# A change to a kernel

A Trainium2 kernel in raw Bass. Each change is traced through the code before it is run; then its result is given, and at the end why.

## The inputs

From the reference program:

~~~python
kernel_name = 'mk_seq_preln_d1_jaxref_r8_6f34af'
~~~

The reference program's inputs, by name, type and shape:

~~~text
L0_attn_x: float32 [4, 512, 256]
L0_attn_W_in: float32 [256, 256]
L0_attn_b_in: float32 [256]
L0_attn_W_gx: float32 [8, 32, 16]
L0_attn_b_gx: float32 [8, 16]
L0_attn_W_ga: float32 [8, 32, 16]
L0_attn_b_ga: float32 [8, 16]
L0_attn_a_real: float32 [128]
L0_attn_a_imag: float32 [128]
L0_attn_W_out: float32 [256, 256]
L0_attn_b_out: float32 [256]
L0_ffn_gate_w: float32 [32, 256]
L0_ffn_w11: float32 [32, 128, 256]
L0_ffn_w33: float32 [32, 128, 256]
L0_ffn_w22: float32 [32, 256, 128]
L0_ffn_sw1: float32 [256, 256]
L0_ffn_sw2: float32 [256, 256]
L0_ffn_sw3: float32 [256, 256]
~~~

## The kernel

This version passes the check below.

~~~python
import concourse.bass as bass
from concourse import mybir
from concourse.alu_op_type import AluOpType as ALU
from contextlib import ExitStack
import math
def preln_recurrence_moe(nc, x, chan, w_in, gate_bd, w_out, b_out, gate_wt, experts, sw13, sw2, out):
    f32 = mybir.dt.float32
    bf16 = mybir.dt.bfloat16
    i32 = mybir.dt.int32
    u32 = mybir.dt.uint32
    ACT = mybir.ActivationFunctionType
    X = mybir.AxisListType.X
    B, SEQ, D = x.shape
    N = B * SEQ
    P = 128
    KD = D // P
    TS = SEQ // P
    NT = N // P
    E, GRP, TOPG, TOPK = 32, 8, 4, 6
    PER = E // GRP
    ROUTE_SCALE = 2.5
    EPS = 1e-5
    CAP = N + P
    PADROW = E * CAP
    ROW = D + 2
    BLOCKS = N * TOPK // P + E
    EW = KD * 2 * P + D
    SHARED_BEFORE = B // 2
    ACT_PADS = 12
    NXS = 8
    NY = 4
    SKIP = 1 << 20
    MAGIC = 1.5 * 2.0 ** 23
    TWO_PI = 6.283185
    LN2H = 0.5 * math.log(2.0)
    xt_d = x.rearrange("b (t p) d -> b p t d", p=P)
    out_d = out.rearrange("b (t p) d -> (b t) p d", p=P)
    bucket = nc.dram_tensor("bucket_rows", (E * CAP + P, ROW), f32)
    choice = nc.dram_tensor("choice_rows", (N * TOPK, D), f32)
    bucket_ap = bucket.ap()
    choice_ap = choice.ap()
    choice_t = choice_ap.rearrange("(n p k) d -> n p (k d)", p=P, k=TOPK)
    ctx = ExitStack()
    with ctx:
        def sb(name, shape, dt=f32):
            return ctx.enter_context(nc.sbuf_tensor(name, shape, dt))
        def sem(name):
            return ctx.enter_context(nc.semaphore(name))
        W = sb("expert_weights", [P, E * EW])
        UNITS = 40
        EARLY = (E * EW - UNITS * SEQ) // EW
        base = E * EW - UNITS * SEQ
        def unit(u, k=1):
            return W[:, base + u * SEQ: base + (u + k) * SEQ]
        XH = [unit(0, 2), unit(2, 2)]
        SN = [unit(4, 2), unit(6, 2)]
        CS = [unit(8, 2), unit(10, 2)]
        GX = [unit(12), unit(13)]
        RHO = [unit(14), unit(15)]
        T = [unit(16 + i) for i in range(8)]
        XNT = unit(24, 2)
        FR = unit(26, 2)
        XN = unit(28, 2)
        AB = sb("turn_abs", [P, 2 * SEQ])
        GU = unit(30, 2)
        RHO2 = unit(32)
        E2 = unit(33)
        Q = unit(34)
        W1 = unit(35)
        ZR = unit(36)
        M2 = unit(37)
        SR = unit(38)
        RR = unit(39)
        resid = sb("resid", [P, NT, D])
        XN2T = sb("xn2_t", [P, B, KD, SEQ])
        PAYS = sb("payload", [P, 2 * TS, TOPK, ROW])
        PAY = [PAYS[:, 0:TS, :, :], PAYS[:, TS:2 * TS, :, :]]
        PADT = sb("pad_rows", [P, ROW])
        w_in_s = sb("w_in_s", [P, KD, D])
        w_out_s = sb("w_out_s", [P, KD, D])
        w_out_n = sb("w_out_n", [P, D])
        bd = sb("gate_blockdiag", [P, 2, KD, P])
        sw13_s = sb("sw13_s", [P, KD, 2, D])
        sw2_s = sb("sw2_s", [P, KD, D])
        gwt_s = sb("gwt_s", [P, KD, E])
        bout_s = sb("bout_s", [P, D])
        chan_s = sb("chan_s", [P, 6])
        ident = sb("ident", [P, P])
        tri = sb("tri", [P, P], bf16)
        ones = sb("ones", [P, P], bf16)
        iota_g = sb("iota_g", [P, GRP])
        iota_e = sb("iota_e", [P, E])
        iota_p = sb("iota_p", [P, 1])
        thr = sb("thr", [P, NT])
        cb0 = sb("bucket_base", [P, E])
        cb = sb("bucket_next", [P, E])
        cst = sb("consts", [P, 4])
        ch = sb("chan_derived", [P, 10])
        st1 = sb("st1", [P, B, TS, 6])
        st2 = sb("st2", [P, B, TS, 6])
        mv1 = sb("mv1", [P, B, TS, 2])
        rs1 = sb("rs1", [P, B, 2, TS])
        mv2 = sb("mv2", [P, B, TS, 2])
        rs2 = sb("rs2", [P, B, 2, TS])
        sc = sb("scores", [P, TS, E])
        sc2 = sb("scores_tmp", [P, TS, E])
        gm = sb("group_max", [P, TS, GRP])
        gv = sb("gv", [P, TS, 8])
        gi = sb("gi", [P, TS, 8], u32)
        gif = sb("gif", [P, TS, TOPG])
        geq = sb("geq", [P, TS, GRP, TOPG])
        gmask = sb("gmask", [P, TS, GRP])
        gmm = sb("gmm", [P, TS, GRP])
        msk = sb("masked", [P, TS, E])
        ev = sb("ev", [P, TS, 8])
        ei = sb("ei", [P, TS, 8], u32)
        eif = sb("eif", [P, TS, TOPK])
        wsum = sb("wsum", [P, 2, TS])
        oh = sb("one_hot", [P, TS * TOPK, E])
        memb = sb("member", [P, TS, E], bf16)
        dpos = sb("dpos", [P, TS, E])
        dest = sb("dest", [P, 2, TS * TOPK], i32)
        destf = sb("destf", [P, TS * TOPK])
        cnt = sb("cnt", [P, 6, E])
        zero_e = sb("zero_e", [P, E])
        cmpb = oh[:].rearrange("p q e -> p (q e)")[:, 0:E * NT].rearrange("p (e n) -> p e n", n=NT)
        tabf = sb("tabf", [P, 4])
        tabs = sb("tabs", [1, 2 * P + E], i32)
        at = [TS * TOPK * ROW]
        flat = PAYS[:, :, :, :].rearrange("p t k r -> p (t k r)")
        def over_payload(n, w):
            at[0] += n * w
            return flat[:, at[0] - n * w:at[0]].rearrange("p (n w) -> p n w", w=w)
        xs = over_payload(NXS, ROW)
        xT = over_payload(2, D)
        sg = over_payload(2, P)
        hh = over_payload(2, P)
        hT = over_payload(2, P)
        yy = over_payload(NY, D)
        xs_idx = xs.bitcast(i32)
        NC = 2 * TS * TOPK * ROW // (TOPK * D)
        SHG = AB
        PS = ctx.enter_context(nc.psum_tensor("PS", [P, 8, 512], f32))
        s_x = [sem(f"x_loaded{b}") for b in range(B)]
        s_win = sem("w_in_loaded")
        s_chw = sem("channel_vectors_loaded")
        s_gatew = sem("gate_weights_loaded")
        s_small = sem("small_weights_loaded")
        s_shw = sem("shared_weights_loaded")
        s_wearly = sem("early_experts_loaded")
        s_wlate = sem("late_experts_loaded")
        s_const = sem("constants_built")
        s_bout = sem("output_bias_added")
        s_dve = sem("dve_chain")
        s_act = sem("act_chain")
        s_pool = sem("pool_chain")
        s_spin = sem("softplus_input")
        s_spout = sem("softplus_log")
        s_chan = sem("channel_constants")
        s_stats1 = sem("ln1_stats")
        s_rstd1 = sem("ln1_rstd")
        s_xn = sem("ln1_rows")
        s_xntp = sem("ln1_transposed_psum")
        s_xnt = sem("ln1_transposed")
        s_xhp = sem("projected_psum")
        s_xh = sem("projected")
        s_gp = sem("gates_psum")
        s_gates = sem("gates")
        s_rho = sem("decay_ready")
        s_turn = sem("turns_reduced")
        s_trig = sem("sines_ready")
        s_m2 = sem("z_squared_abs")
        s_zabs = sem("z_abs_ready")
        s_zt = sem("z_abs_plus_re")
        s_zroot = sem("z_root_ready")
        s_xused = sem("projection_used")
        s_prod = sem("rotated_products")
        s_outp = sem("attention_out_psum")
        s_x1 = sem("first_residual")
        s_stats2 = sem("ln2_stats")
        s_rstd2 = sem("ln2_rstd")
        s_pay = sem("ln2_rows")
        s_xn2p = sem("ln2_transposed_psum")
        s_xn2 = sem("ln2_transposed")
        s_lgp = sem("router_logits_psum")
        s_sc = sem("router_scores")
        s_memb = sem("membership")
        s_posp = sem("positions_psum")
        s_dest = sem("bucket_rows_known")
        s_rep = sem("ln2_rows_repeated")
        s_rowid = sem("output_row_ids")
        s_scat = [sem(f"rows_scattered{b}") for b in range(B)]
        s_padrow = sem("padding_rows_known")
        s_tabf = sem("block_table_columns")
        s_tabp = sem("block_table_psum")
        s_tab = sem("block_table")
        s_padt = sem("padding_tile")
        s_pad = sem("padding_written")
        s_shgp = sem("shared_gate_up_psum")
        s_shs = sem("shared_silu")
        s_shh = sem("shared_hidden")
        s_shyp = sem("shared_out_psum")
        s_resid = sem("second_residual")
        s_xs = [sem(f"block_rows{i}") for i in range(NXS)]
        s_xtp = sem("block_transposed_psum")
        s_xt = sem("block_transposed")
        s_gup = sem("block_gate_up_psum")
        s_sg = sem("block_silu")
        s_hh = sem("block_hidden")
        s_hp = sem("hidden_transposed_psum")
        s_ht = sem("hidden_transposed")
        s_yp = sem("block_out_psum")
        s_y = sem("block_out")
        s_ys = [sem(f"block_scattered{i}") for i in range(NY)]
        s_cin = [sem(f"choices_loaded{i}") for i in range(NC)]
        s_fin = sem("token_tile_summed")
        s_fin_pool = sem("token_tile_summed_pool")
        s_out = [sem(f"token_stored{i}") for i in range(4)]
        block = ctx.enter_context(nc.Block())
        class Chain:
            def __init__(self, eng, s):
                self.eng, self.s, self.n = eng, s, 0
            def add(self, ins):
                ins.then_inc(self.s, 1)
                self.n += 1
            def wait(self):
                self.eng.wait_ge(self.s, self.n)
        def at_least(eng, s, n):
            if n > 0:
                eng.wait_ge(s, n)
        def tiles(b):
            return slice(b * TS, (b + 1) * TS)
        def pad_buckets(eng, which):
            for e in which:
                row = eng.value_load(tabs[0:1, 2 * P + e:2 * P + e + 1], min_val=0, max_val=E * CAP)
                eng.dma_start(bucket_ap[bass.ds(row, P), :], PADT[:]).then_inc(s_pad, 16)
        def pool_sums(n):
            return n % 4 == 3
        def summed(eng, n):
            if pool_sums(n):
                eng.wait_ge(s_fin_pool, n // 4 + 1)
            else:
                eng.wait_ge(s_fin, n - n // 4 + 1)
        def sum_rows(eng, api, chain, n):
            add, o = api.tensor_tensor, (n % NC) * TOPK * D
            eng.wait_ge(s_cin[n % NC], 16 * (n // NC + 1))
            chain.add(add(flat[:, o:o + 3 * D], flat[:, o:o + 3 * D], flat[:, o + 3 * D:o + 6 * D], ALU.add))
            chain.wait()
            chain.add(add(flat[:, o:o + D], flat[:, o:o + D], flat[:, o + D:o + 2 * D], ALU.add))
            chain.add(add(flat[:, o + 2 * D:o + 3 * D], flat[:, o + 2 * D:o + 3 * D], resid[:, n, :], ALU.add))
            chain.wait()
            add(resid[:, n, :], flat[:, o:o + D], flat[:, o + 2 * D:o + 3 * D],
                ALU.add).then_inc(s_fin_pool if pool_sums(n) else s_fin, 1)
        @block.sync
        def _(sp):
            for b in range(B):
                sp.dma_start(resid[:, tiles(b), :], xt_d[b]).then_inc(s_x[b], 16)
                if b == 0:
                    sp.dma_start(w_in_s[:], w_in.rearrange("(k p) n -> p k n", p=P)).then_inc(s_win, 16)
            sp.dma_start(W[:, 0:EARLY * EW].rearrange("p (e w) -> p e w", w=EW), experts[:, 0:EARLY, :]).then_inc(s_wearly, 16)
            sp.dma_start(sw13_s[:], sw13).then_inc(s_shw, 16)
            sp.dma_start(sw2_s[:], sw2).then_inc(s_shw, 16)
            sp.wait_ge(s_padt, 3)
            sp.dma_start(bucket_ap[PADROW:PADROW + P, :], PADT[:]).then_inc(s_pad, 16)
            sp.wait_ge(s_outp, B)
            sp.wait_ge(s_prod, B)
            sp.wait_ge(s_zroot, B)
            sp.dma_start(W[:, EARLY * EW:].rearrange("p (e w) -> p e w", w=EW), experts[:, EARLY:, :]).then_inc(s_wlate, 16)
            sp.wait_ge(s_padrow, 1)
            pad_buckets(sp, range(ACT_PADS, E))
            sp.wait_ge(s_tab, 1)
            sp.wait_ge(s_pad, 16 * (E + 1))
            for b in range(B):
                sp.wait_ge(s_scat[b], 16 * TS * TOPK)
            def load_block(j, slot, tail_rounds):
                if tail_rounds is not None:
                    sp.wait_ge(s_ys[slot % NY], tail_rounds)
                row = sp.value_load(tabs[0:1, bass.ds(j, 1)], min_val=0, max_val=E * CAP)
                sp.dma_start(xs[:, slot, :], bucket_ap[bass.ds(row, P), :]).then_inc(s_xs[slot], 16)
            for j in range(NXS):
                load_block(j, j, None)
            with sp.Fori(NXS, BLOCKS, NXS) as i:
                for u in range(NXS):
                    load_block(i + u, u, (i - NXS) * (16 // NY) + 16 * (u // NY + 1))
            for q in range(NY):
                sp.wait_ge(s_ys[q], 16 * (BLOCKS // NY))
            for n in range(NT):
                if n >= NC:
                    summed(sp, n - NC)
                sp.dma_start(flat[:, (n % NC) * TOPK * D:(n % NC + 1) * TOPK * D], choice_t[n]).then_inc(s_cin[n % NC], 16)
        @block.gpsimd
        def _(pool):
            pch = Chain(pool, s_pool)
            pch.add(nc.gpsimd.memset(ident[:], 0.0))
            pch.add(nc.gpsimd.memset(tri[:], 1.0))
            pch.wait()
            nc.gpsimd.affine_select(out=ident[:], in_=ident[:], compare_op=ALU.not_equal, fill=1.0, base=0,
                                    pattern=[[-1, P]], channel_multiplier=1).then_inc(s_const, 1)
            nc.gpsimd.affine_select(out=tri[:], in_=tri[:], compare_op=ALU.is_gt, fill=0.0, base=0,
                                    pattern=[[1, P]], channel_multiplier=-1).then_inc(s_const, 1)
            nc.gpsimd.memset(ones[:], 1.0).then_inc(s_const, 1)
            nc.gpsimd.iota(iota_g[:], pattern=[[1, GRP]], base=0, channel_multiplier=0,
                           allow_small_or_imprecise_dtypes=True).then_inc(s_const, 1)
            nc.gpsimd.iota(iota_e[:], pattern=[[1, E]], base=0, channel_multiplier=0,
                           allow_small_or_imprecise_dtypes=True).then_inc(s_const, 1)
            nc.gpsimd.iota(iota_p[:], pattern=[[0, 1]], base=0, channel_multiplier=1,
                           allow_small_or_imprecise_dtypes=True).then_inc(s_const, 1)
            nc.gpsimd.iota(thr[:], pattern=[[P, NT]], base=0, channel_multiplier=0,
                           allow_small_or_imprecise_dtypes=True).then_inc(s_const, 1)
            nc.gpsimd.iota(cb0[:], pattern=[[CAP, E]], base=0, channel_multiplier=0,
                           allow_small_or_imprecise_dtypes=True).then_inc(s_const, 1)
            nc.gpsimd.memset(zero_e[:], 0.0).then_inc(s_const, 1)
            nc.gpsimd.memset(PADT[:, 0:D], 0.0).then_inc(s_padt, 1)
            nc.gpsimd.memset(PADT[:, D + 1:D + 2], 0.0).then_inc(s_padt, 1)
            nc.gpsimd.iota(PADT[:, D:D + 1].bitcast(i32), pattern=[[0, 1]], base=SKIP,
                           channel_multiplier=0).then_inc(s_padt, 1)
            pool.wait_ge(s_small, 48)
            for b in range(B):
                pool.wait_ge(s_xn, b + 1)
                nc.gpsimd.tensor_tensor(resid[:, tiles(b), :], resid[:, tiles(b), :],
                                        bout_s[:].unsqueeze(1).to_broadcast([P, TS, D]), ALU.add).then_inc(s_bout, 1)
            def row_ids(b):
                if b >= 2:
                    pool.wait_ge(s_scat[b - 2], 16 * TS * TOPK)
                nc.gpsimd.iota(PAY[b % 2].bitcast(i32)[:, :, :, D], pattern=[[P * TOPK, TS], [1, TOPK]], base=b * SEQ * TOPK,
                               channel_multiplier=TOPK).then_inc(s_rowid, 1)
            def scatter_rows(b):
                pool.wait_ge(s_rowid, b + 1)
                pool.wait_ge(s_rep, b + 1)
                pool.wait_ge(s_dest, b + 1)
                for t in range(TS):
                    for k in range(TOPK):
                        q = t * TOPK + k
                        nc.gpsimd.indirect_dma_start(
                            out=bucket_ap[:, :], out_offset=bass.IndirectOffsetOnAxis(ap=dest[:, b % 2, q:q + 1], axis=0),
                            in_=PAY[b % 2][:, t, k, :], in_offset=None).then_inc(s_scat[b], 16)
            row_ids(0)
            row_ids(1)
            scatter_rows(0)
            for b in range(1, B):
                scatter_rows(b)
                if b + 1 < B:
                    row_ids(b + 1)
            zero, last, last_row = (pool.alloc_register(n) for n in ("row_zero", "row_last", "row_bound"))
            pool.reg_mov(zero, 0)
            pool.reg_mov(last, N * TOPK - 1)
            def scatter(j, slot, ready):
                pool.wait_ge(s_y, ready)
                pool.reg_add(last_row, zero, last)
                nc.gpsimd.indirect_dma_start(
                    out=choice_ap[:, :], out_offset=bass.IndirectOffsetOnAxis(ap=xs_idx[:, slot, D:D + 1], axis=0),
                    in_=yy[:, slot % NY, :], in_offset=None,
                    bounds_check=last_row, oob_is_err=False).then_inc(s_ys[slot % NY], 16)
            with pool.Fori(0, BLOCKS, NXS) as i:
                for u in range(NXS):
                    scatter(i + u, u, i + u + 1)
            for n in range(NT):
                if pool_sums(n):
                    pool.wait_ge(s_resid, n // TS + 1)
                    sum_rows(pool, nc.gpsimd, pch, n)
        @block.scalar
        def _(act):
            ach = Chain(act, s_act)
            A = nc.scalar.activation
            tables = nc.scalar.preload_act_table_set
            EXP_LN, SILU = "natural_log_exp_and_others", "silu_and_others"
            def rstd(mv, rs, s_in, s_out, b):
                act.wait_ge(s_in, b + 1)
                ach.add(A(rs[:, b, 0, :], mv[:, b, :, 1], ACT.Ln, bias=cst[:, 2:3]))
                ach.wait()
                A(rs[:, b, 1, :], rs[:, b, 0, :], ACT.Exp, scale=-0.5).then_inc(s_out, 1)
            def rstd1(b):
                rstd(mv1, rs1, s_stats1, s_rstd1, b)
            def rstd2(b):
                rstd(mv2, rs2, s_stats2, s_rstd2, b)
            def ln1_transposed(b):
                act.wait_ge(s_xntp, b + 1)
                at_least(act, s_xhp, b)
                A(XNT, PS[:, 0:2, :], ACT.Copy).then_inc(s_xnt, 1)
            def projected(b):
                p = b % 2
                act.wait_ge(s_xhp, b + 1)
                at_least(act, s_xused, b - 1)
                for k in range(KD):
                    A(XH[p][:, k * SEQ:(k + 1) * SEQ], PS[:, 2 + k, :], ACT.Identity,
                      bias=chan_s[:, k:k + 1]).then_inc(s_xh, 1)
            def gates(b):
                p = b % 2
                act.wait_ge(s_gp, b + 1)
                A(GX[p], PS[:, 4, :], ACT.Sigmoid, bias=chan_s[:, 2:3]).then_inc(s_gates, 1)
                at_least(act, s_turn, b)
                A(GU[:, 0:SEQ], PS[:, 5, :], ACT.Sigmoid, bias=chan_s[:, 3:4]).then_inc(s_gates, 1)
            def decay(b):
                p = b % 2
                tables(EXP_LN)
                act.wait_ge(s_gates, 2 * b + 2)
                at_least(act, s_prod, b - 1)
                at_least(act, s_m2, b)
                if b == 0:
                    act.wait_ge(s_chan, 1)
                A(RHO[p], GU[:, 0:SEQ], ACT.Exp, scale=ch[:, 1:2]).then_inc(s_rho, 1)
                ach.add(A(RHO2, GU[:, 0:SEQ], ACT.Exp, scale=ch[:, 2:3]))
                ach.wait()
                A(E2, RHO2, ACT.Square, scale=-1.0, bias=1.0).then_inc(s_rho, 1)
            def sines(b):
                p = b % 2
                act.wait_ge(s_turn, b + 1)
                A(SN[p], FR, ACT.Sin, scale=TWO_PI)
                A(CS[p], AB[:], ACT.Sin, scale=-TWO_PI, bias=cst[:, 0:1]).then_inc(s_trig, 1)
            def zabs(b):
                act.wait_ge(s_m2, b + 1)
                ach.add(A(M2, M2, ACT.Ln, bias=cst[:, 1:2]))
                ach.wait()
                A(M2, M2, ACT.Exp, scale=0.5).then_inc(s_zabs, 1)
            def zroots(b):
                act.wait_ge(s_zt, b + 1)
                ach.add(A(M2, M2, ACT.Ln))
                ach.wait()
                A(SR, M2, ACT.Exp, scale=0.5, bias=cst[:, 3:4])
                A(RR, M2, ACT.Exp, scale=-0.5, bias=cst[:, 3:4]).then_inc(s_zroot, 1)
            def ln2_transposed(b):
                act.wait_ge(s_xn2p, b + 1)
                A(XN2T[:, b, :, :], PS[:, 0:2, :], ACT.Copy).then_inc(s_xn2, 1)
            def repeat_rows(b):
                act.wait_ge(s_pay, b + 1)
                for t in range(TS):
                    ins = A(PAY[b % 2][:, t, 1:TOPK, 0:D],
                            PAY[b % 2][:, t, 0, 0:D].unsqueeze(1).to_broadcast([P, TOPK - 1, D]), ACT.Copy)
                ins.then_inc(s_rep, 1)
            def scores(b):
                act.wait_ge(s_lgp, b + 1)
                at_least(act, s_memb, b)
                ach.add(A(sc2[:], PS[:, 2, 0:TS * E].rearrange("p (t e) -> p t e", e=E), ACT.Exp, scale=-1.0))
                ach.wait()
                ach.add(A(sc2[:], sc2[:], ACT.Ln, bias=1.0))
                ach.wait()
                A(sc[:, :, :], sc2[:], ACT.Exp, scale=-1.0).then_inc(s_sc, 1)
            act.dma_start(chan_s[:], chan).then_inc(s_chw, 16)
            act.dma_start(bd[:], gate_bd).then_inc(s_gatew, 16)
            act.dma_start(bout_s[:], b_out.partition_broadcast(P)).then_inc(s_small, 16)
            act.dma_start(w_out_s[:], w_out.rearrange("(k p) n -> p k n", p=P)).then_inc(s_small, 16)
            act.dma_start(gwt_s[:], gate_wt).then_inc(s_small, 16)
            tables(EXP_LN)
            act.wait_ge(s_spin, 1)
            ach.add(A(ch[:, 4:5], ch[:, 3:4], ACT.Exp, scale=-1.0))
            ach.wait()
            A(ch[:, 5:6], ch[:, 4:5], ACT.Ln, bias=1.0).then_inc(s_spout, 1)
            for stage, b in (
                    (rstd1, 0), (rstd1, 1), (ln1_transposed, 0), (rstd1, 2), (rstd1, 3), (projected, 0), (ln1_transposed, 1),
                    (gates, 0), (decay, 0), (projected, 1), (sines, 0), (tables, EXP_LN), (zabs, 0), (zroots, 0),
                    (gates, 1), (decay, 1), (sines, 1), (ln1_transposed, 2), (projected, 2), (gates, 2), (decay, 2),
                    (zabs, 1), (zroots, 1), (rstd2, 0), (sines, 2), (tables, EXP_LN), (ln2_transposed, 0), (scores, 0),
                    (repeat_rows, 0), (zabs, 2), (zroots, 2), (ln1_transposed, 3), (rstd2, 1), (projected, 3), (ln2_transposed, 1),
                    (scores, 1), (gates, 3), (decay, 3), (sines, 3), (repeat_rows, 1), (tables, EXP_LN), (zabs, 3), (zroots, 3),
                    (rstd2, 2), (ln2_transposed, 2), (scores, 2), (repeat_rows, 2),
                    (rstd2, 3), (ln2_transposed, 3), (scores, 3), (repeat_rows, 3)):
                stage(b)
            def shared(b):
                act.wait_ge(s_shgp, b + 1)
                at_least(act, s_shyp, b)
                A(SHG[:].rearrange("p (h n) -> p h n", h=KD), PS[:, 2:4, :], ACT.Silu).then_inc(s_shs, 1)
            def silu(j, r):
                act.wait_ge(s_gup, j + 1)
                if not isinstance(j, int) or j >= 2:
                    act.wait_ge(s_hh, j - 1)
                A(sg[:, r, :], PS[:, 2 + r, 0:P], ACT.Silu).then_inc(s_sg, 1)
            def hidden_t(j, r):
                act.wait_ge(s_hp, j + 1)
                if not isinstance(j, int) or j >= 2:
                    act.wait_ge(s_yp, j - 1)
                A(hT[:, r, :], PS[:, 4 + r, 0:P], ACT.Copy).then_inc(s_ht, 1)
            def rows_t(j, r):
                act.wait_ge(s_xtp, j + 1)
                if not isinstance(j, int) or j >= 2:
                    act.wait_ge(s_gup, j - 1)
                A(xT[:, r, :], PS[:, r, 0:D], ACT.Copy).then_inc(s_xt, 1)
            tables(SILU)
            act.wait_ge(s_padt, 3)
            act.wait_ge(s_padrow, 1)
            pad_buckets(act, range(ACT_PADS))
            for b in range(SHARED_BEFORE):
                shared(b)
            def step(s, u):
                if not isinstance(s, int) or 2 <= s <= BLOCKS + 1:
                    silu(s - 2, u % 2)
                if not isinstance(s, int) or 3 <= s <= BLOCKS + 2:
                    hidden_t(s - 3, (u - 3) % 2)
                if not isinstance(s, int) or s < BLOCKS:
                    rows_t(s, u % 2)
            for s in range(NXS):
                step(s, s)
            with act.Fori(NXS, BLOCKS, NXS) as i:
                for u in range(NXS):
                    step(i + u, u)
            for s in range(BLOCKS, BLOCKS + 4):
                step(s, s)
            for b in range(SHARED_BEFORE, B):
                shared(b)
            for n in range(NT):
                summed(act, n)
                act.dma_start(out_d[n], resid[:, n, :]).then_inc(s_out[n % 4], 16)
            for q in range(4):
                act.wait_ge(s_out[q], 16 * (NT // 4))
        @block.vector
        def _(dve):
            c = Chain(dve, s_dve)
            V = nc.vector
            TT, TSC, STT = V.tensor_tensor, V.tensor_scalar, V.scalar_tensor_tensor
            M, AD, SU = ALU.mult, ALU.add, ALU.subtract
            def stats(src, b, st, mv, s_out):
                for t in range(TS):
                    c.add(V.bn_stats(st[:, b, t, :], src[:, b * TS + t, :]))
                c.wait()
                for t in range(TS):
                    ins = V.bn_aggr(mv[:, b, t, :], st[:, b, t, :])
                ins.then_inc(s_out, 1)
            def ln1_stats(b):
                dve.wait_ge(s_x[b], 16)
                stats(resid, b, st1, mv1, s_stats1)
            def ln1_rows(b):
                dve.wait_ge(s_rstd1, b + 1)
                at_least(dve, s_xntp, b)
                for t in range(TS):
                    ins = TSC(XN[:, t * D:(t + 1) * D], resid[:, b * TS + t, :], mv1[:, b, t, 0:1], rs1[:, b, 1, t:t + 1], SU, M)
                ins.then_inc(s_xn, 1)
            def turns(b):
                dve.wait_ge(s_gates, 2 * b + 2)
                at_least(dve, s_trig, b)
                c.add(V.tensor_tensor_scan(GU[:, SEQ:], GU[:, 0:SEQ], GU[:, 0:SEQ], 0.0, AD, ALU.bypass))
                c.wait()
                c.add(TSC(AB[:], GU, ch[:, 0:1], MAGIC, M, AD))
                c.wait()
                c.add(TSC(AB[:], AB[:], MAGIC, None, SU))
                c.wait()
                c.add(STT(FR, GU, ch[:, 0:1], AB[:], M, SU))
                c.wait()
                TSC(AB[:].bitcast(i32), FR.bitcast(i32), 0x7FFFFFFF, None, ALU.bitwise_and).then_inc(s_turn, 1)
            def z_parts(b):
                p = b % 2
                s, co = SN[p][:, 0:SEQ], CS[p][:, 0:SEQ]
                dve.wait_ge(s_trig, b + 1)
                dve.wait_ge(s_rho, 2 * b + 2)
                c.add(STT(Q, s, 2.0, RHO2, M, M))
                c.wait()
                c.add(TT(W1, Q, s, M))
                c.add(TT(Q, Q, co, M))
                dve.wait_ge(s_dve, c.n - 1)
                c.add(STT(ZR, W1, 1.0, RHO2, AD, SU))
                STT(M2, W1, 2.0, E2, M, AD).then_inc(s_m2, 1)
            def z_sum(b):
                dve.wait_ge(s_zabs, b + 1)
                c.wait()
                c.add(TT(M2, M2, ZR, AD))
                c.wait()
                TSC(M2, M2, 1e-30, None, ALU.max).then_inc(s_zt, 1)
            def gate_input(b):
                p = b % 2
                dve.wait_ge(s_zroot, b + 1)
                dve.wait_ge(s_xh, 2 * b + 2)
                at_least(dve, s_outp, b)
                c.add(TT(Q, Q, RR, M))
                c.add(TT(T[0], XH[p][:, 0:SEQ], GX[p], M))
                ins = TT(T[1], XH[p][:, SEQ:], GX[p], M)
                ins.then_inc(s_xused, 1)
                c.wait()
                c.add(TT(T[2], T[0], SR, M))
                c.add(TT(T[5], T[0], Q, M))
                dve.wait_ge(s_xused, b + 1)
                c.add(TT(T[3], T[1], Q, M))
                c.add(TT(T[4], T[1], SR, M))
                dve.wait_ge(s_dve, c.n - 1)
                c.add(TT(T[2], T[2], T[3], AD))
                dve.wait_ge(s_dve, c.n - 1)
                c.add(TT(T[4], T[4], T[5], SU))
            def rotate_back(b):
                p = b % 2
                s, co = SN[p][:, SEQ:], CS[p][:, SEQ:]
                c.wait()
                c.add(TT(T[0], T[2], co, M))
                c.add(TT(T[1], T[4], s, M))
                c.add(TT(T[3], T[4], co, M))
                c.add(TT(T[5], T[2], s, M))
                dve.wait_ge(s_dve, c.n - 2)
                c.add(TT(T[0], T[0], T[1], AD))
                dve.wait_ge(s_dve, c.n - 1)
                c.add(TT(T[3], T[3], T[5], SU))
            def scan_rotate(b):
                p = b % 2
                s, co = SN[p][:, SEQ:], CS[p][:, SEQ:]
                c.wait()
                c.add(V.tensor_tensor_scan(T[6], RHO[p], T[0], 0.0, M, AD))
                c.add(V.tensor_tensor_scan(T[7], RHO[p], T[3], 0.0, M, AD))
                dve.wait_ge(s_dve, c.n - 1)
                TT(T[1], T[6], co, M)
                TT(T[4], T[6], s, M)
                c.wait()
                TT(T[2], T[7], s, M)
                TT(T[5], T[7], co, M).then_inc(s_prod, 1)
            def residual1(b):
                dve.wait_ge(s_outp, b + 1)
                dve.wait_ge(s_bout, b + 1)
                TT(resid[:, tiles(b), :], resid[:, tiles(b), :],
                   PS[:, 6:8, :].rearrange("p a (c d) -> p (a c) d", d=D), AD).then_inc(s_x1, 1)
                dve.wait_ge(s_x1, b + 1)
                stats(resid, b, st2, mv2, s_stats2)
            def ln2_rows(b):
                dve.wait_ge(s_rstd2, b + 1)
                if b >= 2:
                    dve.wait_ge(s_scat[b - 2], 16 * TS * TOPK)
                for t in range(TS):
                    ins = TSC(PAY[b % 2][:, t, 0, 0:D], resid[:, b * TS + t, :],
                              mv2[:, b, t, 0:1], rs2[:, b, 1, t:t + 1], SU, M)
                ins.then_inc(s_pay, 1)
            def choose(b):
                dve.wait_ge(s_sc, b + 1)
                c.add(V.tensor_reduce(gm[:], sc[:, :, :].rearrange("p t (g m) -> p t g m", m=PER), X, ALU.max))
                c.wait()
                for t in range(TS):
                    c.add(V.max(gv[:, t, :], gm[:, t, :]))
                c.wait()
                for t in range(TS):
                    c.add(V.max_index(gi[:, t, :], gv[:, t, :], gm[:, t, :]))
                c.wait()
                c.add(V.tensor_copy(gif[:], gi[:, :, 0:TOPG]))
                c.wait()
                for t in range(TS):
                    c.add(TT(geq[:, t, :, :], iota_g[:].unsqueeze(2).to_broadcast([P, GRP, TOPG]),
                             gif[:, t, :].unsqueeze(1).to_broadcast([P, GRP, TOPG]), ALU.is_equal))
                c.wait()
                c.add(V.tensor_reduce(gmask[:], geq[:], X, ALU.max))
                c.wait()
                c.add(TSC(gmm[:], gmask[:], 1.0, None, SU))
                tg = TS * GRP
                c.add(TT(msk[:].rearrange("p t (g m) -> p (t g) m", m=PER), sc[:].rearrange("p t (g m) -> p (t g) m", m=PER),
                         gmask[:].rearrange("p t g -> p (t g)").unsqueeze(2).to_broadcast([P, tg, PER]), M))
                c.wait()
                c.add(TT(msk[:].rearrange("p t (g m) -> p (t g) m", m=PER), msk[:].rearrange("p t (g m) -> p (t g) m", m=PER),
                         gmm[:].rearrange("p t g -> p (t g)").unsqueeze(2).to_broadcast([P, tg, PER]), AD))
                c.wait()
                for t in range(TS):
                    c.add(V.max(ev[:, t, :], msk[:, t, :]))
                c.wait()
                for t in range(TS):
                    c.add(V.max_index(ei[:, t, :], ev[:, t, :], msk[:, t, :]))
                c.add(V.tensor_reduce(wsum[:, 0, :], ev[:, :, 0:TOPK], X, AD))
                c.wait()
                c.add(V.tensor_copy(eif[:], ei[:, :, 0:TOPK]))
                c.add(V.reciprocal(wsum[:, 1, :], wsum[:, 0, :]))
                dve.wait_ge(s_dve, c.n - 1)
                c.add(TT(oh[:], iota_e[:].unsqueeze(1).to_broadcast([P, TS * TOPK, E]),
                         eif[:].rearrange("p t k -> p (t k)").unsqueeze(2).to_broadcast([P, TS * TOPK, E]), ALU.is_equal))
                c.wait()
                V.tensor_reduce(memb[:], oh[:].rearrange("p (t k) e -> p t e k", k=TOPK), X, ALU.max).then_inc(s_memb, 1)
                c.add(STT(PAY[b % 2][:, :, :, D + 1], ev[:, :, 0:TOPK], ROUTE_SCALE,
                          wsum[:, 1, :].unsqueeze(2).to_broadcast([P, TS, TOPK]), M, M))
            def places(b):
                dve.wait_ge(s_posp, b + 1)
                if b == 0:
                    c.add(V.tensor_copy(cb[:], cb0[:]))
                c.wait()
                c.add(TT(dpos[:], PS[:, 3, 0:TS * E].rearrange("p (t e) -> p t e", e=E),
                         cb[:].unsqueeze(1).to_broadcast([P, TS, E]), AD))
                c.wait()
                c.add(TT(cb[:], cb[:], PS[:, 3, TS * E:TS * E + E], AD))
                for t in range(TS):
                    c.add(TT(oh[:, t * TOPK:(t + 1) * TOPK, :], oh[:, t * TOPK:(t + 1) * TOPK, :],
                             dpos[:, t, :].unsqueeze(1).to_broadcast([P, TOPK, E]), M))
                c.wait()
                c.add(V.tensor_reduce(destf[:], oh[:], X, AD))
                c.wait()
                V.tensor_copy(dest[:, b % 2, :], destf[:]).then_inc(s_dest, 1)
            V.memset(cst[:, 0:1], math.pi / 2)
            V.memset(cst[:, 1:2], 1e-37)
            V.memset(cst[:, 2:3], EPS)
            V.memset(cst[:, 3:4], -LN2H)
            dve.wait_ge(s_chw, 16)
            TSC(ch[:, 3:4].bitcast(i32), chan_s[:, 4:5].bitcast(i32), 0x7FFFFFFF, None, ALU.bitwise_and).then_inc(s_spin, 1)
            TSC(ch[:, 0:1], chan_s[:, 5:6], 1.0 / (2 * math.pi), None, M)
            c.add(TSC(ch[:, 7:8], chan_s[:, 4:5], 0.0, None, ALU.max))
            ln1_stats(0)
            dve.wait_ge(s_spout, 1)
            c.add(TT(ch[:, 6:7], ch[:, 7:8], ch[:, 5:6], AD))
            c.wait()
            TSC(ch[:, 1:2], ch[:, 6:7], -8.0, None, M)
            TSC(ch[:, 2:3], ch[:, 6:7], -16.0, None, M).then_inc(s_chan, 1)
            ln1_stats(1)
            ln1_rows(0)
            ln1_stats(2)
            ln1_stats(3)
            dve.wait_ge(s_small, 48)
            TSC(w_out_n[:], w_out_s[:, 0, :], -1.0, None, M).then_inc(s_chan, 1)
            dve.wait_ge(s_const, 9)
            for stage, b in (
                    (ln1_rows, 1), (turns, 0), (ln1_rows, 2), (z_parts, 0), (z_sum, 0), (gate_input, 0),
                    (turns, 1), (rotate_back, 0), (scan_rotate, 0), (z_parts, 1), (z_sum, 1), (turns, 2), (residual1, 0),
                    (gate_input, 1), (ln1_rows, 3), (ln2_rows, 0), (rotate_back, 1), (scan_rotate, 1), (z_parts, 2), (choose, 0),
                    (z_sum, 2), (residual1, 1), (places, 0), (gate_input, 2), (ln2_rows, 1), (rotate_back, 2),
                    (scan_rotate, 2), (turns, 3), (choose, 1), (z_parts, 3), (places, 1), (z_sum, 3), (residual1, 2),
                    (gate_input, 3), (ln2_rows, 2), (rotate_back, 3), (scan_rotate, 3), (choose, 2),
                    (places, 2), (residual1, 3), (ln2_rows, 3), (choose, 3), (places, 3)):
                stage(b)
            CN, CBK, CUM, LE, TMP = 0, 1, 2, 3, 4
            c.wait()
            V.tensor_copy(tabs[0:1, 2 * P:2 * P + E], cb[0:1, :]).then_inc(s_padrow, 1)
            c.add(TT(cnt[:, CN, :], cb[:], cb0[:], SU))
            c.wait()
            c.add(TT(cmpb, cnt[:, CN, :].unsqueeze(2).to_broadcast([P, E, NT]),
                     thr[:].unsqueeze(1).to_broadcast([P, E, NT]), ALU.is_gt))
            c.wait()
            c.add(V.tensor_reduce(cnt[:, CBK, :], cmpb, X, AD))
            c.wait()
            c.add(V.tensor_tensor_scan(cnt[:, CUM, :], cnt[:, CBK, :], zero_e[:], 0.0, AD, AD))
            c.wait()
            c.add(TSC(cnt[:, LE, :], cnt[:, CUM, :], iota_p[:, 0:1], None, ALU.is_le))
            c.wait()
            c.add(TT(cnt[:, TMP, :], cnt[:, LE, :], cnt[:, CBK, :], M))
            c.add(V.tensor_reduce(tabf[:, 0:1], cnt[:, LE, :], X, AD))
            c.wait()
            c.add(V.tensor_reduce(tabf[:, 1:2], cnt[:, TMP, :], X, AD))
            c.wait()
            c.add(TT(tabf[:, 1:2], iota_p[:], tabf[:, 1:2], SU))
            c.wait()
            c.add(TSC(tabf[:, 1:2], tabf[:, 1:2], float(P), None, M))
            c.wait()
            c.add(STT(tabf[:, 2:3], tabf[:, 0:1], float(CAP), tabf[:, 1:2], M, AD))
            c.wait()
            TSC(tabf[:, 2:3], tabf[:, 2:3], float(PADROW), None, ALU.min).then_inc(s_tabf, 1)
            TSC(tabf[:, 3:4], tabf[:, 0:1], float(E - 1), float(EW), ALU.min, M).then_inc(s_tabf, 1)
            dve.wait_ge(s_tabp, 1)
            V.tensor_copy(tabs[0:1, 0:2 * P], PS[0:1, 0, 0:2 * P]).then_inc(s_tab, 1)
            def shared_hidden(b):
                dve.wait_ge(s_shs, b + 1)
                TT(SHG[:].rearrange("p (h n) -> p h n", h=KD), SHG[:].rearrange("p (h n) -> p h n", h=KD),
                   PS[:, 4:6, :], M).then_inc(s_shh, 1)
            def shared_out(b):
                dve.wait_ge(s_shyp, b + 1)
                TT(resid[:, tiles(b), :], resid[:, tiles(b), :],
                   PS[:, 6:8, :].rearrange("p a (c d) -> p (a c) d", d=D), AD).then_inc(s_resid, 1)
            for b in range(SHARED_BEFORE):
                shared_hidden(b)
                shared_out(b)
            def hidden(j, r, slot):
                dve.wait_ge(s_sg, j + 1)
                if not isinstance(j, int) or j >= 2:
                    dve.wait_ge(s_hp, j - 1)
                STT(hh[:, r, :], sg[:, r, :], xs[:, slot, D + 1:D + 2], PS[:, 2 + r, P:2 * P], M, M).then_inc(s_hh, 1)
            def block_out(j, r, slot, scattered):
                dve.wait_ge(s_yp, j + 1)
                if scattered is not None:
                    dve.wait_ge(s_ys[slot], scattered)
                V.tensor_copy(yy[:, slot, :], PS[:, 6 + r, 0:D]).then_inc(s_y, 1)
            def step(s, u):
                fixed = isinstance(s, int)
                if not fixed or 2 <= s <= BLOCKS + 1:
                    hidden(s - 2, u % 2, (u - 2) % NXS)
                if not fixed or 4 <= s:
                    j = s - 4
                    if fixed:
                        scattered = 16 * (j // NY) if j >= NY else None
                    else:
                        scattered = (s - u) * (16 // NY) + 16 * ((u - 4) // NY)
                    block_out(j, u % 2, (u - 4) % NY, scattered)
            for s in range(NXS):
                step(s, s)
            with dve.Fori(NXS, BLOCKS, NXS) as i:
                for u in range(NXS):
                    step(i + u, u)
            for s in range(BLOCKS, BLOCKS + 4):
                step(s, s)
            for n in range(NT):
                late = n // TS + SHARED_BEFORE
                if n % TS == 0 and late < B:
                    shared_hidden(late)
                if not pool_sums(n):
                    sum_rows(dve, V, c, n)
                if n % TS == TS - 1 and late < B:
                    shared_out(late)
        @block.tensor
        def _(pe):
            mm = nc.tensor.matmul
            def ln1_transpose(b):
                pe.wait_ge(s_xn, b + 1)
                at_least(pe, s_xnt, b)
                at_least(pe, s_xn2, b - 2)
                for t in range(TS):
                    for k in range(KD):
                        ins = nc.tensor.transpose(PS[:, k, t * P:(t + 1) * P], XN[:, t * D + k * P:t * D + (k + 1) * P], ident[:])
                ins.then_inc(s_xntp, 1)
            def project(b):
                pe.wait_ge(s_xnt, b + 1)
                at_least(pe, s_xh, 2 * b)
                at_least(pe, s_dest, b - 2)
                at_least(pe, s_sc, b - 2)
                for m in range(KD):
                    for k in range(KD):
                        ins = mm(PS[:, 2 + m, :], w_in_s[:, k, m * P:(m + 1) * P], XNT[:, k * SEQ:(k + 1) * SEQ],
                                 start=(k == 0), stop=(k == KD - 1))
                ins.then_inc(s_xhp, 1)
            def gate(b):
                pe.wait_ge(s_xh, 2 * b + 2)
                at_least(pe, s_gates, 2 * b)
                for g in range(2):
                    for k in range(KD):
                        ins = mm(PS[:, 4 + g, :], bd[:, g, k, :], XH[b % 2][:, k * SEQ:(k + 1) * SEQ],
                                 start=(k == 0), stop=(k == KD - 1))
                ins.then_inc(s_gp, 1)
            def ln2_transpose(b):
                pe.wait_ge(s_pay, b + 1)
                pe.wait_ge(s_xnt, min(b + 3, B))
                at_least(pe, s_xn2, b)
                for t in range(TS):
                    for k in range(KD):
                        ins = nc.tensor.transpose(PS[:, k, t * P:(t + 1) * P], PAY[b % 2][:, t, 0, k * P:(k + 1) * P], ident[:])
                ins.then_inc(s_xn2p, 1)
            def logits(b):
                pe.wait_ge(s_xn2, b + 1)
                pe.wait_ge(s_xh, 2 * min(b + 3, B))
                at_least(pe, s_sc, b)
                for t in range(TS):
                    for k in range(KD):
                        ins = mm(PS[:, 2, t * E:(t + 1) * E], XN2T[:, b, k, t * P:(t + 1) * P], gwt_s[:, k, :],
                                 start=(k == 0), stop=(k == KD - 1))
                ins.then_inc(s_lgp, 1)
            def out_project(b):
                pe.wait_ge(s_prod, b + 1)
                at_least(pe, s_x1, b)
                parts = ((T[1], w_out_s[:, 0, :]), (T[2], w_out_n[:]), (T[4], w_out_s[:, 1, :]), (T[5], w_out_s[:, 1, :]))
                for t in range(TS):
                    for n, (h, w) in enumerate(parts):
                        ins = mm(PS[:, 6 + t // 2, (t % 2) * D:(t % 2 + 1) * D], h[:, t * P:(t + 1) * P], w,
                                 start=(n == 0), stop=(n == len(parts) - 1))
                ins.then_inc(s_outp, 1)
            def positions(b):
                pe.wait_ge(s_memb, b + 1)
                at_least(pe, s_dest, b)
                for t in range(TS):
                    for v in range(t + 1):
                        mm(PS[:, 3, t * E:(t + 1) * E], (tri if v == t else ones)[:], memb[:, v, :], start=(v == 0), stop=(v == t))
                for v in range(TS):
                    ins = mm(PS[:, 3, TS * E:TS * E + E], ones[:], memb[:, v, :], start=(v == 0), stop=(v == TS - 1))
                ins.then_inc(s_posp, 1)
            pe.wait_ge(s_const, 1)
            pe.wait_ge(s_win, 16)
            ln1_transpose(0)
            project(0)
            ln1_transpose(1)
            pe.wait_ge(s_gatew, 16)
            gate(0)
            project(1)
            gate(1)
            pe.wait_ge(s_const, 9)
            pe.wait_ge(s_small, 48)
            pe.wait_ge(s_chan, 2)
            for stage, b in (
                    (ln1_transpose, 2), (project, 2), (gate, 2), (out_project, 0), (ln2_transpose, 0), (logits, 0),
                    (out_project, 1), (ln1_transpose, 3), (positions, 0), (project, 3), (ln2_transpose, 1), (gate, 3), (logits, 1),
                    (out_project, 2), (positions, 1), (ln2_transpose, 2), (logits, 2),
                    (out_project, 3), (positions, 2), (ln2_transpose, 3), (logits, 3), (positions, 3)):
                stage(b)
            pe.wait_ge(s_tabf, 2)
            mm(PS[0:1, 0, 0:P], tabf[:, 2:3], ident[:], start=True, stop=True)
            mm(PS[0:1, 0, P:2 * P], tabf[:, 3:4], ident[:], start=True, stop=True).then_inc(s_tabp, 1)
            def shared(b):
                pe.wait_ge(s_dest, B)
                at_least(pe, s_shh, b)
                for h in range(KD):
                    for g in range(2):
                        for k in range(KD):
                            ins = mm(PS[:, 2 + 2 * g + h, :], sw13_s[:, k, g, h * P:(h + 1) * P], XN2T[:, b, k, :],
                                     start=(k == 0), stop=(k == KD - 1))
                ins.then_inc(s_shgp, 1)
                pe.wait_ge(s_shh, b + 1)
                at_least(pe, s_resid, b)
                for t in range(TS):
                    for h in range(KD):
                        ins = mm(PS[:, 6 + t // 2, (t % 2) * D:(t % 2 + 1) * D], SHG[:, h * SEQ + t * P:h * SEQ + (t + 1) * P],
                                 sw2_s[:, h, :], start=(h == 0), stop=(h == KD - 1))
                ins.then_inc(s_shyp, 1)
            pe.wait_ge(s_shw, 32)
            for b in range(SHARED_BEFORE):
                shared(b)
            pe.wait_ge(s_resid, SHARED_BEFORE)
            pe.wait_ge(s_tab, 1)
            pe.wait_ge(s_wearly, 16)
            pe.wait_ge(s_wlate, 16)
            def expert_of(j):
                reg = pe.alloc_register()
                pe.reg_load(reg, tabs[0:1, bass.ds(j + P, 1)])
                return pe.snap(reg, donate=True, min_val=0, max_val=(E - 1) * EW)
            def rows_t(j, r, slot, loads):
                pe.wait_ge(s_xs[slot], loads)
                for k in range(KD):
                    ins = nc.tensor.transpose(PS[:, r, k * P:(k + 1) * P], xs[:, slot, k * P:(k + 1) * P], ident[:])
                ins.then_inc(s_xtp, 1)
            def gate_up(j, r, w):
                pe.wait_ge(s_xt, j + 1)
                for k in range(KD):
                    ins = mm(PS[:, 2 + r, 0:2 * P], xT[:, r, k * P:(k + 1) * P], W[:, bass.ds(w + k * 2 * P, 2 * P)],
                             start=(k == 0), stop=(k == KD - 1))
                ins.then_inc(s_gup, 1)
            def hidden_t(j, r):
                pe.wait_ge(s_hh, j + 1)
                nc.tensor.transpose(PS[:, 4 + r, 0:P], hh[:, r, :], ident[:]).then_inc(s_hp, 1)
            def down(j, r, w):
                pe.wait_ge(s_ht, j + 1)
                if not isinstance(j, int) or j >= 2:
                    pe.wait_ge(s_y, j - 1)
                mm(PS[:, 6 + r, 0:D], hT[:, r, :], W[:, bass.ds(w + KD * 2 * P, D)], start=True, stop=True).then_inc(s_yp, 1)
            def step(s, u, at):
                fixed = isinstance(s, int)
                if not fixed or 2 <= s <= BLOCKS + 1:
                    gate_up(s - 2, u % 2, at[u] if u in at else expert_of(s - 2))
                if not fixed or 4 <= s:
                    down(s - 4, u % 2, at[u - 2] if u - 2 in at else expert_of(s - 4))
                if not fixed or 3 <= s <= BLOCKS + 2:
                    hidden_t(s - 3, (u - 3) % 2)
                if not fixed or s < BLOCKS:
                    loads = 16 * (s // NXS + 1) if fixed else (s - u) * (16 // NXS) + 16
                    rows_t(s, u % 2, u % NXS, loads)
                if not fixed or 1 <= s <= BLOCKS:
                    at[u + 1] = expert_of(s - 1)
            at = {}
            for s in range(NXS):
                step(s, s, at)
            with pe.Fori(NXS, BLOCKS, NXS) as i:
                at = {}
                for u in range(NXS):
                    step(i + u, u, at)
            at = {}
            for s in range(BLOCKS, BLOCKS + 4):
                step(s, s, at)
            pe.wait_ge(s_y, BLOCKS)
            for b in range(SHARED_BEFORE, B):
                shared(b)
_LAUNCH = ["x", "chan", "w_in", "gate_bd", "w_out", "b_out", "gate_wt", "experts", "sw13", "sw2"]
def kernel(**inputs):
    import numpy as _np
    import concourse.bacc as _bacc
    from concourse import mybir as _mybir
    from concourse.bass_utils import run_bass_kernel_spmd as _run
    a = {k: _np.asarray(v) for k, v in inputs.items()}
    P = 128
    chan = _np.stack([a["L0_attn_b_in"][:P], a["L0_attn_b_in"][P:], a["L0_attn_b_gx"].reshape(P), a["L0_attn_b_ga"].reshape(P),
                      a["L0_attn_a_real"], a["L0_attn_a_imag"]], axis=1)
    E, F, D = a["L0_ffn_w11"].shape
    K = D // P
    w13 = _np.stack([a["L0_ffn_w11"], a["L0_ffn_w33"]])
    w13 = w13.reshape(2, E, F, K, P).transpose(4, 1, 3, 0, 2).reshape(P, E, K * 2 * F)
    w2 = a["L0_ffn_w22"].transpose(2, 0, 1)
    sw13 = _np.stack([a["L0_ffn_sw1"], a["L0_ffn_sw3"]])
    sw13 = sw13.reshape(2, sw13.shape[1], K, P).transpose(3, 2, 0, 1)
    sw2 = a["L0_ffn_sw2"].T.reshape(K, P, D).transpose(1, 0, 2)
    H, GI, GO = a["L0_attn_W_gx"].shape
    bd = _np.zeros((P, 2, K, P), a["L0_attn_W_gx"].dtype)
    for g, name in enumerate(("L0_attn_W_gx", "L0_attn_W_ga")):
        for h in range(H):
            k, r = divmod(h * GI, P)
            bd[r:r + GI, g, k, h * GO:(h + 1) * GO] = a[name][h]
    laid = dict(x=a["L0_attn_x"], chan=chan, w_in=a["L0_attn_W_in"], gate_bd=bd,
                w_out=a["L0_attn_W_out"], b_out=a["L0_attn_b_out"],
                gate_wt=a["L0_ffn_gate_w"].T.reshape(K, P, E).transpose(1, 0, 2),
                experts=_np.concatenate([w13, w2], axis=2), sw13=sw13, sw2=sw2)
    nc = _bacc.Bacc("TRN2", target_bir_lowering=False, num_devices=1)
    arrays, args = {}, []
    for name in _LAUNCH:
        v = _np.ascontiguousarray(laid[name])
        arrays[f"in_{name}"] = v
        args.append(nc.dram_tensor(f"in_{name}", v.shape, _mybir.dt.from_np(v.dtype), kind="ExternalInput").ap())
    shape = a["L0_attn_x"].shape
    args.append(nc.dram_tensor("out_0", shape, _mybir.dt.float32, kind="ExternalOutput").ap())
    preln_recurrence_moe(nc, *args)
    r = _run(nc, [arrays], core_ids=[0])
    return r.results[0]["out_0"]
~~~

## The check

Each version is built for the chip and then run in the instruction-level simulator with its race detector on. The run must end, and the outputs must be finite and agree with the reference within bounds. A version can fail by a data race, a semaphore race, a deadlock, NaN or inf, wrong values, a read of memory that it has not written, or a refusal by the build. The simulator fills memory that was never written with NaN and refuses most reads of bytes that still belong to an earlier tile.

## Change 1, to the kernel above

~~~diff
--- before.py
+++ after.py
@@ -461,18 +461,12 @@
                 A(SHG[:].rearrange("p (h n) -> p h n", h=KD), PS[:, 2:4, :], ACT.Silu).then_inc(s_shs, 1)
             def silu(j, r):
                 act.wait_ge(s_gup, j + 1)
-                if not isinstance(j, int) or j >= 2:
-                    act.wait_ge(s_hh, j - 1)
                 A(sg[:, r, :], PS[:, 2 + r, 0:P], ACT.Silu).then_inc(s_sg, 1)
             def hidden_t(j, r):
                 act.wait_ge(s_hp, j + 1)
-                if not isinstance(j, int) or j >= 2:
-                    act.wait_ge(s_yp, j - 1)
                 A(hT[:, r, :], PS[:, 4 + r, 0:P], ACT.Copy).then_inc(s_ht, 1)
             def rows_t(j, r):
                 act.wait_ge(s_xtp, j + 1)
-                if not isinstance(j, int) or j >= 2:
-                    act.wait_ge(s_gup, j - 1)
                 A(xT[:, r, :], PS[:, r, 0:D], ACT.Copy).then_inc(s_xt, 1)
             tables(SILU)
             act.wait_ge(s_padt, 3)
@@ -741,8 +735,6 @@
                 shared_out(b)
             def hidden(j, r, slot):
                 dve.wait_ge(s_sg, j + 1)
-                if not isinstance(j, int) or j >= 2:
-                    dve.wait_ge(s_hp, j - 1)
                 STT(hh[:, r, :], sg[:, r, :], xs[:, slot, D + 1:D + 2], PS[:, 2 + r, P:2 * P], M, M).then_inc(s_hh, 1)
             def block_out(j, r, slot, scattered):
                 dve.wait_ge(s_yp, j + 1)
@@ -903,17 +895,15 @@
                 nc.tensor.transpose(PS[:, 4 + r, 0:P], hh[:, r, :], ident[:]).then_inc(s_hp, 1)
             def down(j, r, w):
                 pe.wait_ge(s_ht, j + 1)
-                if not isinstance(j, int) or j >= 2:
-                    pe.wait_ge(s_y, j - 1)
                 mm(PS[:, 6 + r, 0:D], hT[:, r, :], W[:, bass.ds(w + KD * 2 * P, D)], start=True, stop=True).then_inc(s_yp, 1)
             def step(s, u, at):
                 fixed = isinstance(s, int)
                 if not fixed or 2 <= s <= BLOCKS + 1:
                     gate_up(s - 2, u % 2, at[u] if u in at else expert_of(s - 2))
+                if not fixed or 3 <= s <= BLOCKS + 2:
+                    hidden_t(s - 3, (u - 3) % 2)
                 if not fixed or 4 <= s:
                     down(s - 4, u % 2, at[u - 2] if u - 2 in at else expert_of(s - 4))
-                if not fixed or 3 <= s <= BLOCKS + 2:
-                    hidden_t(s - 3, (u - 3) % 2)
                 if not fixed or s < BLOCKS:
                     loads = 16 * (s // NXS + 1) if fixed else (s - u) * (16 // NXS) + 16
                     rows_t(s, u % 2, u % NXS, loads)
~~~

### Trace

1. The diff, in order.
 - ACT `silu`: drops the `s_hh` wait (guards sg[r]).
 - ACT `hidden_t`: drops the `s_yp` wait (guards hT[r]).
 - ACT `rows_t`: drops the `s_gup` wait (guards xT[r]).
 - DVE `hidden`: drops the `s_hp` wait (guards hh[r]).
 - PE `down`: drops the `s_y` wait (guards PSUM bank 6+r).
 - PE `step`: `hidden_t(s-3)` now comes before `down(s-4)`.

2. Sizes. TS=4, N=2048 and TOPK=6 give BLOCKS = 2048*6/128+32 = 128. The prologue runs steps 0..7, the loop 8..127, the epilogue 128..131. PE step s is now gate_up(s-2), hidden_t(s-3), down(s-4), rows_t(s). ACT does silu(s-2), hidden_t(s-3), rows_t(s). DVE does hidden(s-2), then block_out(s-4).

3. Can silu(j) overwrite sg[r] while hidden(j-2) reads it? silu(j) waits `s_gup >= j+1`. gate_up(j) is in PE step j+2. In step j+1, PE hidden_t(j-2) waited `s_hh >= j-1`, which is hidden(j-2) finished. For j=10: step 11 waits s_hh >= 9, and gate_up(10) follows in step 12. For j=127, step 128 still runs hidden_t(125). The same chain protects bank 2+r against gate_up. Ordered throughout.

4. Can ACT hidden_t(j) overwrite hT[r] before down(j-2) has read it? down(j-2) is in PE step j+2 and PE hidden_t(j) in step j+3, and `s_hp >= j+1` comes from the latter. The Trainium skill's TensorE page says matmuls start and complete in program order, and a transpose is a matmul. This closes, last trip included.

5. xT[r]: gate_up(j-2) precedes rows_t(j) in PE step j, so `s_xtp >= j+1` implies that the read is over. Bank r: gate_up(j-2) waits `s_xt >= j-1` before rows_t(j) writes, so ACT's copy j-2 is done.

6. hh[r]: DVE hidden(j) waits `s_sg >= j+1`. Before silu(j), ACT in step j+1 ran hidden_t(j-2), which waited `s_hp >= j-1`. PE's read of hh is finished.

7. Does the reorder expose bank 4+r? PE hidden_t(j) in step j+3 now precedes down(j-1). The previous down, down(j-2) in step j+2, waited `s_ht >= j-1`, so ACT's read for j-2 has finished. For j=10, down(8) waited s_ht >= 9. It holds with nothing to spare.

8. Does the reorder create a cycle? hidden_t(s-3) needs DVE step s-1, whose predecessors include block_out(s-6). That needs down(s-6), from PE step s-2. Its scatter wait concerns an older block, which needs no later PE work. No cycle.

9. Bank 6+r: what orders down(j) after block_out(j-2)? Its own wait `s_ht >= j+1` leads to PE hidden_t(j), then to `s_hh >= j+1`, hidden(j) in DVE step j+2. block_out(j-2) is in that same DVE step but after hidden(j), so this path does not cover it. The moved line supplies another: in PE step j+4, hidden_t(j+1) waits `s_hh >= j+2`, from hidden(j+1) in DVE step j+3, which follows block_out(j-2) on the strict FIFO DVE queue. For j=10, step 14 waits s_hh >= 12 and block_out(8) was in DVE step 12. Covered.

10. The last trips. down(126), step 130: hidden_t(127) runs, waiting s_hh >= 128. hidden(127) is in DVE step 129, after block_out(124) in step 128. Covered.
 down(127), step 131: the guard `3 <= s <= BLOCKS + 2` stops at 130, so there is no hidden_t(128). The strongest DVE wait is still s_hh >= 128, raised by hidden(127) in DVE step 129. block_out(125) follows it there.

11. Same bank? down(127) has r = 131 % 2 = 1, bank 7, columns 0:D. block_out(125) has r = 129 % 2 = 1 and reads `PS[:, 6 + r, 0:D]`, the same bytes. Other paths: `s_ht >= 128` comes from ACT, which never waits on `s_y`; rows_t ended at step 127; the expert register was loaded at step 128; `pe.wait_ge(s_y, BLOCKS)` comes after the epilogue. block_out(125) may also be held by `dve.wait_ge(s_ys[slot], scattered)`, here 16*31, for block 121's scatter. Nothing orders PE's write against DVE's read.

12. Forecast: the four SBUF guards are redundant, and the bank 6+r guard is redundant for every block but the last. down(127) against block_out(125) on bank 7 is an unordered PSUM write and read, which the race detector should report. Wrong values would need unlucky timing and rank below it.

Verdict before the run: it fails with a data race (chance of passing: 8 in 100).

### Result

The version failed with a data race.

~~~text
PsumBankConflict: PSUM bank conflict (core 0): PE WRITE(PS) and the earlier DVE READ(PS) both use PSUM bank 7, partitions 0-31, and nothing orders them: the earlier instruction is DVE instruction #677 and engine PE is only synchronized with DVE instructions through #676.
Prior Instruction I-2405 : DVE TensorCopy wait:S[block_scattered1]>=496 out=[dt.float32@payload_set+9792:[[12384, 128], [1, 256]]] in=[dt.float32@PS_set+3584:[[4096, 128], [1, 256]]]  update:S[block_out]++1
Current Instruction I-3424 :  PE Matmult out=[dt.float32@PS_set+3584:[[4096, 128], [1, 256]]] in=[dt.float32@expert_weights_set:R[PE_tmp_3422][[24576, 128], [1, 256]], dt.float32@payload_set+9408:[[12384, 128], [1, 128]]] start_tensor_calc=True stop_tensor_calc=True tile_size=(128, 128) tile_position=(0, 0)  update:S[block_out_psum]++1
~~~

## Trying a fix

Steps 10 and 11 found it: PE I-3424 is down(127), DVE #677 (I-2405) is block_out(125), its 496 being 16*31, both on bank 7. PE is synchronized only through #676. The repair makes down(127) alone wait for s_y at 126.

~~~diff
--- before.py
+++ after.py
@@ -896,4 +896,6 @@
             def down(j, r, w):
                 pe.wait_ge(s_ht, j + 1)
+                if isinstance(j, int) and j == BLOCKS - 1:
+                    pe.wait_ge(s_y, j - 1)
                 mm(PS[:, 6 + r, 0:D], hT[:, r, :], W[:, bass.ds(w + KD * 2 * P, D)], start=True, stop=True).then_inc(s_yp, 1)
             def step(s, u, at):
~~~

Waiting for s_y at 126 puts block_out(125) before down(127); the later increments on s_y come from the same DVE queue after the counted ones. No cycle arises: block_out(125) needs down(125) from PE step 129 and the scatter of block 121, both earlier. Blocks 0 to 126 keep the ordering from the moved hidden_t. The remaining risk is a fault after the epilogue that the stop hid, but shared still waits for s_y at BLOCKS. Chance of passing: 93 in 100.

The patched version passed the check.

The run confirms that down(127) was the only unordered place the check could find. It does not prove each deleted wait redundant on its own, since no run took the hunks apart, and the patched version was not run on a chip. The patch cures the fault with one wait. It brings back one trip of the deleted line; the other deletions and the reorder stay.

## Why change 1 failed

The rule is in the Trainium skill's PSUM page: a TensorE write that meets a VectorE read of one bank and quadrant raises `PSUM_COLLISION` and can return wrong data. A chip is therefore exposed whenever the two overlap, and if the matmul finishes first, `block_out(125)` copies the output of block 127. Neither was tried on a chip. Before the change, `pe.wait_ge(s_y, j - 1)` in `down` gave this order for every block from 2 on.

The trace in hindsight. Steps 9 to 11 decided it, and they hold. Step 9 found that `hidden_t(j+1)` supplies the order the deleted wait used to give, and steps 10 and 11 ran the epilogue to the one `down` that has no `hidden_t` before it in its own step. The patched version keeps the other deletions and the reorder, so the doubts closed in steps 3 to 8, and the cover in step 9 for earlier blocks, stand in the simulator.

To carry over. When a per-iteration wait is dropped because another stage of a software pipeline implies it, run the prologue and epilogue trips by hand. Check that the stage still runs before each access that relies on it, the last included, since its own guard may end earlier.
